# Relational graph layer, then masked multi-head neighbour attention, over 625 nodes

A Trainium2 kernel in raw Bass, and a series of changes to it. Each change is traced through the code, then its result is given.

The five engines run hand-ordered instruction streams on one core, tied together only by counting semaphores. One-hot matmuls first count the edges per destination window into `adjT`; the rows sorted by node type go through their weights, and a ring of units on banks 5 to 7 builds the relational layer, the transposed weights, the mask and the query, key and value operands, many of them split into a high and a low float32r part. Attention then walks one list, `attention`, on the tensor, scalar and vector engines: scores alternate between banks 0-1 and 2-3, `smax` adds the mask and takes the row minimum of the negated scores, `turn` and `fill` transpose the exponentials, `pv` multiplies them by the values, and `rb`, `msg`, `ff` and `out` normalise and project. GPSIMD copies key parts and makes the low message parts, and buffers are reused after waits that cover their last readers.

## The inputs

The reference program's inputs, by name, type and shape:

~~~text
x: float32 [625, 512]
src: int32 [10000]
dst: int32 [10000]
edge_type_3: int32 [10000]
node_type_3: int32 [625]
L0_gnn_W_rel: float32 [3, 512, 512]
L0_gnn_b_rel: float32 [3, 512]
L0_gnn_W_self: float32 [3, 512, 512]
L0_gnn_b_self: float32 [3, 512]
L1_gnn_W_qkv: float32 [1536, 512]
L1_gnn_b_qkv: float32 [1536]
L1_gnn_W_ff: float32 [512, 512]
L1_gnn_b_ff: float32 [512]
~~~

## The kernel

This version passes the check below. Parts that the changes do not touch are left out, as marked.

~~~python
from contextlib import ExitStack
import concourse.bass as bass
from concourse import mybir
F32 = mybir.dt.float32
F32R = mybir.dt.float32r
F16 = mybir.dt.float16
F8 = mybir.dt.float8e4
U32 = mybir.dt.uint32
I32 = mybir.dt.int32
ALU = mybir.AluOpType
ACT = mybir.ActivationFunctionType
AX = mybir.AxisListType
P = 128
BIG = 1.0e30
EPS = 1e-5
EXACT16 = 2048
def gnn_kernel(nc, x_d, src_d, dst_d, etype_d, ntype_d, wrel_d, brel_d, wself_d, bself_d,
               wqkv_d, bqkv_d, wff_d, bff_d, out_d):
    N, D = x_d.shape
    E = src_d.shape[0]
    R = wrel_d.shape[0]
    T = wself_d.shape[0]
    DK = 64
    H = D // DK
    KD = D // P
    NT = -(-N // P)
    NP = NT * P
    LAST = N - (NT - 1) * P
    EVEN = LAST // 16 * 16
    EL = 125
    EC = E // EL
    WIN = 32
    NW = NP // WIN
    G, F = 6, 1
    PIPE_FROM, PIPE_OVER = 8, 11
    HALF = NP // 2
    SORTED = NT + T - 1
    SP = SORTED * P
    KEYS = NT * R * WIN
    SCALE = float(DK) ** -0.5
    BG = 32
    BROWS = 2 * BG + R + T
    NS, NPR = 3, 6
    assert (N, D, E, R, T) == (625, 512, 10000, 3, 3) and EC * EL == E
    with ExitStack() as ctx:
        def sb(name, shape, dt):
            return ctx.enter_context(nc.sbuf_tensor(name, shape, dt))
        def sem(name):
            return ctx.enter_context(nc.semaphore(name))
        xs = sb("xs", [P, NT, D], F32)
        ident = sb("ident", [P, P], F32)
        ident_r = sb("ident_r", [P, P], F32R)
        ident16 = sb("ident16", [P, P], F16)
        bhl = sb("bhl", [BROWS, D], F32R)
        bv_rows = sb("bv_rows", [P, D], F32)
        bff_rows = sb("bff_rows", [P, D], F32)
        ybuf = sb("ybuf", [P, 2, D], F32)
        edges_i = sb("edges_i", [EC, 3, EL], I32)
# ... lines 59 to 70 left out
        cover = ybuf[0:NW, 1, 0:3 * EC].rearrange("w (k c) -> w k c", k=3)
        win_c = sb("win_c", [NW, 4], F32)
        type_base = sb("type_base", [P, T + 1], F32)
        tile_off = sb("tile_off", [1, 2, 8], F32)
        tile_off_i = sb("tile_off_i", [1, 8], I32)
        place_u = sb("place_u", [P, NT], U32)
        stats = sb("stats", [P, NT, 6], F32)
        mv = sb("mv", [P, 2, NT, 2], F32)
        rstd = sb("rstd", [P, 2, NT, 2], F32)
        warm = sb("warm", [P, 2], F32)
        shift = sb("shift", [P, 2, NT], F32)
        eps_c = sb("eps_c", [P, 1], F32)
        mask_add = sb("mask_add", [P, NT, NP], F32)
        neg_max = sb("neg_max", [P, NT, H], F32)
        denom = sb("denom", [P, NT, H], F32)
        recip = sb("recip", [P, 2, H], F32)
        norm = sb("norm", [P, H], F32)
        Z_BYTES = 2 * KD * NP * 4
        W_BYTES = 2 * KD * D * 4
        RAW_BYTES = KD * D * 4
        ctx.enter_context(nc.sbuf_tensor("arena", [P, 167936 // 4], F32))
        arena0 = nc.sbuf_base - 167936
        def place(name, offset, shape, dt):
            return nc.alloc_sbuf_tensor_at(name, shape, dt, offset=arena0 + offset)
# ... lines 95 to 117 left out
        pick_iota = place("pick_iota", o_r4 + 57248, [EC, NW, G], F32)
        tiles_i = place("tiles_i", o_r4 + 57728, [EC, 2, EL], I32)
        mcount = place("mcount", o_r4 + 39040, [P, 2, 512], F32)
        edges_f = place("edges_f", o_r4 + 58752, [EC, 3, EL], F32)
        below = place("below", o_r4 + 60256, [P, P], F32)
        ones = place("ones", o_r4 + 60768, [P, P], F32)
        bounds = place("bounds", o_r4 + 64000, [1, 3, 32], I32)
        bounds_f = place("bounds_f", o_r4 + 64384, [1, 4, 32], F32)
        tile_iota = place("tile_iota", o_r4 + 61280, [P, 8], F32)
        full = place("full", o_r4 + 61312, [P, NT], F32)
        above = place("above", o_r4 + 61344, [P, T, NT], F32)
        place_f = place("place_f", o_r4 + 61408, [P, NT, T], F32)
        place_n = place("place_n", o_r4 + 61472, [P, NT], F32)
        zero_rows = place("zero_rows", o_ss, [P, D], F32)
# ... lines 132 to 147 left out
        sorted_d = nc.dram_tensor("sorted_rows", [SP, D], F32, kind="Internal").ap()
        self_d = nc.dram_tensor("self_rows", [SP, D], F32, kind="Internal").ap()
        norm_hl = place("norm_hl", o_r4 + 35328, [P, 2, H, DK], F32R)
        banks = ctx.enter_context(nc.psum_tensor("banks", [P, 8, 512], F32))
# ... lines 152 to 223 left out
        def z_units(r):
            return [("z", r, dt, half) for dt in range(KD) for half in range(2)]
# ... lines 226 to 244 left out
        number = {u: n for n, u in enumerate(ring)}
        def bank(u):
            return banks[:, 5 + number[u] % 3, :]
        pipe_side = {w: [] for w in range(NW)}
# ... lines 249 to 253 left out
        def pipe_bank(u):
            return banks[:, 2 + pipe_no[u] % 3, :]
# ... lines 256 to 258 left out
        def m_cols(part):
            return (0, 4 * P) if part == 0 else (4 * P, P)
        TURN, PV, RB, FF, FF_STEP = 3.2, 2.8, 10.8, 2.2, 0.3
# ... lines 262 to 266 left out
            placed += [(at, "turn", f), (at + 0.1, "fill", f)]
        pv_at = [turn_at[((2 * n + 2) * NT - 1) // 4] + PV for n in range(NT * KD)]
        placed += [(pv_at[n // 2 * 2 + 1], "pv", n) for n in range(NT * KD)]
        for it in range(NT):
            msg_at = max(pv_at[(it + 1) * KD - 1], it * H + RB) + 0.1
            placed += [((it + 1) * H, "norm", it), (it * H + RB, "rb", it)]
            if it < NT - 1:
                placed += [(msg_at, "msg", it * KD + a) for a in range(KD)]
                placed += [(msg_at + FF + FF_STEP * kt, "ff", it * KD + kt) for kt in range(KD)]
                placed.append((msg_at + FF + FF_STEP * (KD - 1) + 0.1, "out", it))
            else:
                pair_at = [max(pv_at[it * KD + a // 2 * 2 + 1], it * H + RB) + 0.1 for a in range(KD)]
                placed += [(pair_at[a], "msg", it * KD + a) for a in range(KD)]
                placed += [(pair_at[-1] + FF_STEP * kt, "ff", it * KD + kt) for kt in range(KD)]
                placed.append((pair_at[-1] + FF_STEP * KD, "out", it))
        attention = [(kind, n) for _, kind, n in sorted(placed, key=lambda step: step[0])]
        KCOPY = [(a, hh) for a in range(KD) for hh in range(2)]
        KCOPY_DVE = [(a, 1) for a in range(KD - 2, KD)]
        KCOPY_POOL = [c for c in KCOPY if c not in KCOPY_DVE]
        def pv_place(it, a):
            return banks[:, 4, a * P:(a + 1) * P] if it < NT - 1 else banks[:, a, 0:P]
        def split_count(n):
            return 4 * min(n, KD) + 2 * max(n - KD, 0)
        WINDOW_CHUNKS, PICK, PICKED, BOUNDS, EDGE_KEYS, MASKS, BIASES = 3, 6, 7, 10, 11, 14, 16
        BIASES_IN = 9 * 16
        FILLS = 25
        b_raw = ybuf[0:BROWS, 0, :]
        block = ctx.enter_context(nc.Block())
        @block.sync
        def _(sp):
# ... lines 297 to 304 left out
            def self_weights(t):
                sp.dma_start(w_self[:, t * KD * D:(t + 1) * KD * D].rearrange("p (k n) -> p k n", k=KD),
                             wself_d[t].rearrange("(k p) n -> p k n", p=P)).then_inc(s_wself[t], 16)
            self_weights(0)
            sp.wait_ge(s_scat, 16 * NT)
            for half, (t0, t1) in enumerate(((0, 2), (2, SORTED))):
                sp.dma_start(hs[:, t0:t1, :], sorted_d[t0 * P:t1 * P, :].rearrange("(t p) d -> p t d", p=P)
                             ).then_inc(s_hs[half], 16)
            self_weights(1)
            self_weights(2)
# ... lines 315 to 339 left out
        def _(pool):
            nc.gpsimd.memset(ntype_i[:], 0).then_inc(s_fill, 1)
            nc.gpsimd.memset(xs[:, NT - 1, :], 0.0).then_inc(s_fill, 1)
            nc.gpsimd.memset(ident[:], 0.0).then_inc(s_fill, 1)
            pool.wait_ge(s_fill, 3)
            nc.gpsimd.affine_select(out=ident[:], in_=ident[:], compare_op=ALU.not_equal, fill=1.0, base=0,
# ... lines 346 to 354 left out
            nc.gpsimd.memset(picked[:], 0.0).then_inc(s_fill, 1)
            nc.gpsimd.iota(iota[:], [[1, KEYS]], base=1, channel_multiplier=0,
                           allow_small_or_imprecise_dtypes=True).then_inc(s_fill, 1)
            nc.gpsimd.memset(edge_keys[:], 0.0).then_inc(s_fill, 1)
            pool.wait_ge(s_fill, 4)
            nc.gpsimd.tensor_copy(ident16[:], ident[:]).then_inc(s_fill, 1)
            nc.gpsimd.tensor_copy(ident_r[:], ident[:]).then_inc(s_ident, 1)
            nc.gpsimd.memset(zero_rows[:], 0.0).then_inc(s_fill, 1)
            nc.gpsimd.memset(ones[:], 1.0).then_inc(s_fill, 1)
            nc.gpsimd.memset(type_base[:], 0.0).then_inc(s_fill, 1)
            nc.gpsimd.iota(tile_iota[:], [[1, 8]], base=0, channel_multiplier=0,
                           allow_small_or_imprecise_dtypes=True).then_inc(s_fill, 1)
            nc.gpsimd.iota(full[:], [[P, NT]], base=0, channel_multiplier=0,
# ... lines 368 to 378 left out
            def weights_lo(q, kt):
                pool.wait_ge(s_whi, q + 1)
                nc.gpsimd.tensor_tensor(w_hl[q % 2][:, 1, kt], raw[q % 2][:, kt],
                                        w_hl[q % 2][:, 0, kt].bitcast(F32), ALU.subtract).then_inc(s_wlo, 1)
            pool.wait_ge(s_place, 1)
            pool.wait_ge(s_zero, 16)
# ... lines 385 to 401 left out
            for n, u in enumerate(m_units):
# ... lines 403 to 406 left out
                nc.gpsimd.tensor_tensor(mask_add[:, it, c0:c0 + cn], mask_add[:, it, c0:c0 + cn],
                                        mlog[:, n % 2, 0:cn], ALU.subtract).then_inc(s_mask, 1)
            for kt in range(KD):
                weights_lo(2, kt)
# ... lines 411 to 414 left out
            pool.wait_ge(s_xb, NT)
            for n, (a, hh) in enumerate(KCOPY_POOL):
                pool.wait_ge(s_qk, split_count(a + 1))
                if n:
                    pool.wait_ge(s_kcl, n)
                me, other = 64 * hh, 64 - 64 * hh
                nc.gpsimd.tensor_copy(k_lo[other:other + 64, 2 * a + hh, :],
                                      k_lo[me:me + 64, 2 * a + hh, :].bitcast(F32)).then_inc(s_kcl, 1)
            pool.wait_ge(s_kcl, len(KCOPY_POOL))
            for n in range(NT * KD):
                it, a = divmod(n, KD)
                pool.wait_ge(s_mhi, n + 1)
                nc.gpsimd.tensor_tensor(msgT[:, it % 2, 1, a], msg_f[:, a], msgT[:, it % 2, 0, a].bitcast(F32),
                                        ALU.subtract).then_inc(s_mlo, 1)
        @block.scalar
        def _(act):
# ... lines 431 to 441 left out
            def weights_hi(q):
                act.wait_ge(s_raw[q % 2], 16 * (q // 2 + 1))
                if q < 2:
                    act.wait_ge(s_pipe, len(pipe))
                else:
                    act.wait_ge(s_gemm, q - 1)
                nc.scalar.activation(w_hl[q % 2][:, 0], raw[q % 2][:], ACT.Copy).then_inc(s_whi, 1)
            def standard_deviation(layer, t0, t1, count):
                act.wait_ge(s_var, count)
                nc.scalar.activation(rstd[:, layer, t0:t1, 0], mv[:, layer, t0:t1, 1], ACT.Sqrt,
                                     bias=eps_c[:]).then_inc(s_std, 1)
            def store_window(w):
                act.wait_ge(s_slot, G * (w + 1))
                nc.scalar.activation(adjT[:, :, :, w * WIN:(w + 1) * WIN],
                                     banks[:, w % 2, 0:NT * R * WIN].rearrange("p (t r i) -> p t r i", t=NT, r=R),
                                     ACT.Copy).then_inc(s_adj, 1)
            act.wait_ge(s_fill, FILLS)
            nc.scalar.activation(warm[:, 0:1], eps_c[:], ACT.Sqrt)
            act.wait_ge(s_x, 48)
            act.dma_start(sorted_d.rearrange("(t p) d -> p t d", p=P),
                          zero_rows[:].unsqueeze(1).broadcast_to([P, SORTED, D])).then_inc(s_zero, 16)
            store_window(0)
            standard_deviation(0, 0, NT, 1)
            act.wait_ge(s_factor, 1)
            def rows0(it):
                nc.scalar.activation(in0[:, it, :], xs[:, it, :], ACT.Relu, bias=shift[:, 0, it:it + 1],
                                     scale=rstd[:, 0, it, 1:2]).then_inc(s_y0, 1)
            def h16_hi(it):
                act.wait_ge(s_y0, it + 1)
                nc.scalar.activation(h16[:, 0, it, :], in0[:, it, :], ACT.Copy).then_inc(s_h16hi, 1)
            for it in range(NT):
                rows0(it)
            act.dma_start(bv_rows[:], bqkv_d[2 * D:3 * D].partition_broadcast(P)).then_inc(s_bias, 16)
            act.dma_start(bff_rows[:], bff_d.partition_broadcast(P)).then_inc(s_bias, 16)
            def unit_part(u):
# ... lines 477 to 495 left out
                        act.wait_ge(s_mask, len(m_units))
                    to = wqkvT[:, 0, kt, g * D:(g + 1) * D] if g < 3 else wffT[:, 0, kt, :]
                    ins = nc.scalar.activation(to, bank(u), ACT.Copy)
                else:
                    _, a, half = u
                    n = a if kind == "k" else KD + a
                    if n == 0:
                        act.wait_ge(s_keys, BIASES)
                    if n >= 2:
                        act.wait_ge(s_qk, split_count(n - 1))
                    ins = nc.scalar.activation(qk_f[:, n % 2, half * HALF:(half + 1) * HALF], bank(u)[:, 0:HALF],
                                               ACT.Identity, bias=bqk[:, n:n + 1],
                                               scale=-SCALE if kind == "q" else 1.0)
                ins.then_inc(s_uhi, 1)
            def pipe_copy(u):
                kind, t = u
                act.wait_ge(s_pipe, pipe_no[u] + 1)
                if kind == "turn":
                    to = hsT[:, t % 4]
                    if t >= 4:
                        act.wait_ge(s_pipe, pipe_no[("self", t - 4)] + 1)
                    ins = nc.scalar.activation(to, pipe_bank(u).rearrange("p (k i) -> p k i", k=KD), ACT.Copy)
                else:
                    ins = nc.scalar.activation(hs[:, t, :], pipe_bank(u), ACT.Copy)
                ins.then_inc(s_pcopy, 1)
            for w in range(NW):
# ... lines 522 to 525 left out
                if w == 4:
                    act.wait_ge(s_bias, BIASES_IN)
                    nc.scalar.activation(bhl[:], b_raw, ACT.Copy).then_inc(s_bhi, 1)
                if 9 <= w < 9 + NT:
                    h16_hi(w - 9)
            weights_hi(0)
            n_ln = 0
            for u in schedule:
# ... lines 534 to 544 left out
                if u[0] == "ln":
# ... lines 546 to 548 left out
                    if it >= 2:
                        act.wait_ge(s_unit, number[("h2T", it - 2, 0)] + 1)
                    nc.scalar.activation(ybuf[:, it % 2, :], xs[:, it, :], ACT.Identity, bias=shift[:, 1, it:it + 1],
                                         scale=rstd[:, 1, it, 1:2]).then_inc(s_y, 1)
# ... lines 553 to 557 left out
                unit_part(u)
                if u[0] == "k" and u[2] == 1:
                    a = u[1]
                    for hh in range(2):
                        me, other = 64 * hh, 64 - 64 * hh
                        act.wait_ge(s_qk, 4 * a + hh + 1)
                        nc.scalar.activation(k_hi[other:other + 64, 2 * a + hh, :],
                                             k_hi[me:me + 64, 2 * a + hh, :].bitcast(F32), ACT.Copy
                                             ).then_inc(s_kcp, 1)
                if u[0] == "q" and u[2] == 1:
                    a = u[1]
                    act.wait_ge(s_uhi, act_done[u])
                    for hh in range(2):
                        me = 64 * hh
                        nc.scalar.activation(q_st[me:me + 64, 2 * a + hh, :], qk_f[me:me + 64, (KD + a) % 2, :],
                                             ACT.Copy).then_inc(s_qhi, 1)
            for step in attention:
                kind, n = step
                if kind == "exp":
                    it, h = divmod(n, H)
                    act.wait_ge(s_smax, n + 1)
                    if n >= NPR:
                        act.wait_ge(s_tr, -(-(n - NPR + 1) * NT // 4))
# ... lines 581 to 583 left out
                elif kind == "fill" and n % 2 == 0:
                    act.wait_ge(s_tr, n + 1)
                    if 4 * n + 3 >= NT * H:
                        act.wait_ge(s_pv, (4 * n + 3 - NT * H) // (2 * NT) + 1)
                    nc.scalar.activation(pT[:, 4 * n % (NT * H):4 * n % (NT * H) + 4, :],
                                         banks[:, 5 + n % 2, :].rearrange("p (s i) -> p s i", s=4), ACT.Copy
                                         ).then_inc(s_pta, 1)
                elif kind == "rb":
                    act.wait_ge(s_rb, n + 1)
                    if n >= 1:
                        act.wait_ge(s_msg, KD * n)
                    nc.scalar.activation(r_sb[:], banks[:, 7, :].rearrange("p (a i) -> p a i", a=KD), ACT.Copy
                                         ).then_inc(s_rsb, 1)
                elif kind == "msg":
                    it, a = divmod(n, KD)
                    act.wait_ge(s_msg, n + 1)
                    if it >= 2:
                        act.wait_ge(s_ff, it - 1)
                    nc.scalar.activation(msgT[:, it % 2, 0, a], msg_f[:, a], ACT.Copy).then_inc(s_mhi, 1)
        @block.vector
        def _(dve):
            links = [0]
            def chain(ins):
                links[0] += 1
                ins.then_inc(s_chain, 1)
                dve.wait_ge(s_chain, links[0])
            nc.vector.memset(b_raw, 0.0).then_inc(s_b0, 1)
            dve.wait_ge(s_dst, 16)
            nc.vector.tensor_reduce(chunk_mm[:, 0:1], edges_i[:, 1, :], AX.X, ALU.min).then_inc(s_keys, 1)
            nc.vector.tensor_reduce(chunk_mm[:, 1:2], edges_i[:, 1, :], AX.X, ALU.max).then_inc(s_keys, 1)
            nc.vector.tensor_scalar(tiles_i[:, 1, :], edges_i[:, 1, :], 5, None, ALU.arith_shift_right)
            dve.wait_ge(s_edges, 32)
# ... lines 616 to 620 left out
            def statistics(layer, it):
                chain(nc.vector.bn_stats(stats[:, it, :], xs[:, it, :]))
                return nc.vector.bn_aggr(mv[:, layer, it, :], stats[:, it, :])
# ... lines 624 to 639 left out
            nc.vector.scalar_tensor_tensor(out=edges_f[:, 0, :], in0=tiles_i[:, 0, :], scalar=-float(P),
                                           in1=edges_i[:, 0, :], op0=ALU.mult, op1=ALU.add).then_inc(s_keys, 1)
            nc.vector.tensor_scalar(edges_f[:, 1, :], edges_f[:, 1, :], 1.0, None, ALU.add).then_inc(s_keys, 1)
            dve.wait_ge(s_prep, 2)
# ... lines 644 to 649 left out
            def window_bounds():
                dve.wait_ge(s_prep, 4)
                brow = banks[0:1, 3, 0:2 * NW]
                chain(nc.vector.tensor_copy(bounds_f[:, 0:2, 0:NW], brow.rearrange("p (b w) -> p b w", b=2)))
                chain(nc.vector.scalar_tensor_tensor(out=bounds_f[:, 2, 0:NW], in0=bounds_f[:, 0, 0:NW], scalar=1.0,
                                                     in1=bounds_f[:, 1, 0:NW], op0=ALU.add, op1=ALU.max))
                chain(nc.vector.tensor_tensor(bounds_f[:, 3, 0:NW], bounds_f[:, 2, 0:NW], bounds_f[:, 0, 0:NW],
                                              ALU.subtract))
                chain(nc.vector.tensor_reduce(bounds_f[:, 3, NW:NW + 1], bounds_f[:, 3, 0:NW], AX.X, ALU.max))
                nc.vector.tensor_copy(bounds[:, 2, 0:NW + 1], bounds_f[:, 3, 0:NW + 1]).then_inc(s_keys, 1)
                nc.vector.tensor_copy(bounds[:, 0, 0:NW], bounds_f[:, 0, 0:NW]).then_inc(s_keys, 1)
                nc.vector.tensor_copy(bounds[:, 1, 0:NW], bounds_f[:, 2, 0:NW]).then_inc(s_keys, 1)
            def chunk_keys():
                nc.vector.tensor_copy(edge_keys[0:EL, :, 0:EC], banks[0:EL, 2, 192:192 + 2 * EC]
                                      .rearrange("p (k c) -> p k c", k=2)).then_inc(s_keys, 1)
            def node_types():
                dve.wait_ge(s_nodes, 32)
                nc.vector.tensor_copy(ntype_f[:], ntype_i[:]).then_inc(s_type, 1)
            def type_masks():
                dve.wait_ge(s_prep, 5)
                for t in range(T):
                    nc.vector.tensor_scalar(type_mask[:, :, t], banks[:, 4, 400:400 + NT], float(t), None,
                                            ALU.is_equal).then_inc(s_type, 1)
# ... lines 673 to 685 left out
            def tile_types():
                chain(nc.vector.tensor_scalar(tile_off[:, 0, :], tile_iota[0:1, :], type_base[0:1, 1:2], None,
                                              ALU.is_ge))
                chain(nc.vector.scalar_tensor_tensor(out=tile_off[:, 1, :], in0=tile_iota[0:1, :],
                                                     scalar=type_base[0:1, 2:3], in1=tile_off[:, 0, :],
                                                     op0=ALU.is_ge, op1=ALU.add))
                nc.vector.tensor_scalar(tile_off_i[:], tile_off[:, 1, :], float(KD * D), None, ALU.mult
                                        ).then_inc(s_place, 1)
            def masks():
                dve.wait_ge(s_fill, FILLS)
                dve.wait_ge(s_type, 1 + T)
                for g in range(3):
                    nc.vector.tensor_copy(mask6[:, :, g * BG + R:g * BG + R + T], type_mask[:]
                                          ).then_inc(s_keys, 1)
            def biases():
                dve.wait_ge(s_prep, 7)
                nc.vector.tensor_copy(bqk[:, 0:KD], banks[:, 5, KD:2 * KD]).then_inc(s_keys, 1)
                nc.vector.tensor_scalar(bqk[:, KD:2 * KD], banks[:, 5, 0:KD], -SCALE, None, ALU.mult
                                        ).then_inc(s_keys, 1)
            def factors(layer, t0, t1):
                chain(nc.vector.reciprocal(rstd[:, layer, t0:t1, 1], rstd[:, layer, t0:t1, 0]))
                nc.vector.scalar_tensor_tensor(out=shift[:, layer, t0:t1], in0=mv[:, layer, t0:t1, 0], scalar=-1.0,
                                               in1=rstd[:, layer, t0:t1, 1], op0=ALU.mult, op1=ALU.mult
                                               ).then_inc(s_factor, 1)
            def one_hots(to_row, to_key, row, key, w):
                nc.vector.tensor_scalar(to_row, iota[:, 0:P], -1.0, row, ALU.add, ALU.is_equal)
                return key_one_hot(to_key, key, w)
            def key_one_hot(to_key, key, w):
                return nc.vector.tensor_scalar(to_key, iota[:], float(KEYS * w), key, ALU.add, ALU.is_equal)
            def hot_group(w):
                par = w % 2
                if w >= 2:
                    dve.wait_ge(s_slot, G * (w - 1))
                nc.vector.tensor_tensor(row_hot[:, par], iota[:, 0:P].unsqueeze(1).broadcast_to([P, G, P]),
                                        picked_row[:, w * G:(w + 1) * G].unsqueeze(2).broadcast_to([P, G, P]),
                                        ALU.is_equal)
                for k in range(G):
                    n = w * G + k
                    key_one_hot(key_hot[:, par, k, :], picked[:, 1, n:n + 1], w).then_inc(s_hot, 1)
            def all_groups():
                with dve.If(widest > G):
                    dve.wait_ge(s_adj, NW)
                    for w in range(NW):
# ... lines 729 to 741 left out
                        nc.vector.tensor_tensor(
                            adjT_res[:, :, :, w * WIN:(w + 1) * WIN], counts, adjT[:, :, :, w * WIN:(w + 1) * WIN],
                            ALU.subtract, saturate=False).then_inc(s_stored, 1)
                nc.vector.engine_nop().then_inc(s_whole, 1)
            def unit_part(u):
# ... lines 747 to 757 left out
                elif kind == "cnt":
# ... lines 759 to 762 left out
                    nc.vector.tensor_tensor(cnt6[lo_rows, cols], b[lo_rows, 0:HALF],
                                            cnt6[lo_rows, cols].bitcast(F32), ALU.subtract).then_inc(s_ufree, 1)
                elif kind == "z":
                    _, r, dt, half = u
# ... lines 767 to 770 left out
                elif kind == "wt":
                    _, g, kt = u
                    to = (lambda part: wqkvT[:, part, kt, g * D:(g + 1) * D]) if g < 3 else \
                         (lambda part: wffT[:, part, kt, :])
                    nc.vector.tensor_tensor(to(1), b, to(0).bitcast(F32), ALU.subtract).then_inc(s_ufree, 1)
                elif kind == "m":
                    _, it, part = u
# ... lines 778 to 783 left out
                    nc.vector.tensor_scalar(mask_add[:, it, c0:c0 + cn], b[:, 0:cn], 0.0, BIG,
                                            ALU.is_equal, ALU.mult).then_inc(s_ufree, 1)
                elif kind == "v":
                    jt = u[1]
# ... lines 788 to 797 left out
            def split_q(a):
                f = qk_f[:, (KD + a) % 2, :]
                for hh in range(2):
                    me, other = 64 * hh, 64 - 64 * hh
                    dve.wait_ge(s_qhi, 2 * a + hh + 1)
                    nc.vector.tensor_tensor(q_st[other:other + 64, 2 * a + hh, :], f[me:me + 64],
                                            q_st[me:me + 64, 2 * a + hh, :].bitcast(F32), ALU.subtract
                                            ).then_inc(s_qk, 1)
            def split_k(a):
                f = qk_f[:, a % 2, :]
                for hh in range(2):
                    me = 64 * hh
                    nc.vector.tensor_copy(k_hi[me:me + 64, 2 * a + hh, :], f[me:me + 64]).then_inc(s_qk, 1)
                for hh in range(2):
                    me = 64 * hh
                    dve.wait_ge(s_qk, 4 * a + hh + 1)
                    nc.vector.tensor_tensor(k_lo[me:me + 64, 2 * a + hh, :], f[me:me + 64],
                                            k_hi[me:me + 64, 2 * a + hh, :].bitcast(F32), ALU.subtract
                                            ).then_inc(s_qk, 1)
                    if (a, hh) in KCOPY_DVE:
                        other = 64 - 64 * hh
                        dve.wait_ge(s_qk, 4 * a + hh + 3)
                        nc.vector.tensor_copy(k_lo[other:other + 64, 2 * a + hh, :],
                                              k_lo[me:me + 64, 2 * a + hh, :].bitcast(F32)).then_inc(s_kcd, 1)
            dve.wait_ge(s_keys, PICKED)
            dve.wait_ge(s_fill, 11)
            chain(nc.vector.tensor_scalar(picked_row[:], picked[:, 0, :], 1.0, None, ALU.add))
            node_types()
            hot_group(0)
            type_masks()
# ... lines 828 to 844 left out
            for w in range(NW):
# ... lines 846 to 854 left out
                if w == 10:
                    dve.wait_ge(s_bhi, 1)
                    nc.vector.tensor_tensor(bhl[BG:BG + R + T, :], b_raw[BG:BG + R + T, :],
                                            bhl[BG:BG + R + T, :].bitcast(F32), ALU.subtract).then_inc(s_blo, 1)
            all_groups()
            for u in schedule:
# ... lines 861 to 875 left out
            for step in attention:
                kind, n = step
                if kind == "smax":
# ... lines 879 to 884 left out
                    nc.vector.tensor_tensor_reduce(
                        s_sb[:, n % NS, :].rearrange("p (a j) -> p a j", a=2), banks[:, c:c + 2, 0:HALF],
                        mask_add[:, it, :].rearrange("p (a j) -> p a j", a=2), 1.0, 3.0e38, ALU.add, ALU.min,
                        neg_max[:, it, h:h + 1]).then_inc(s_smax, 1)
                    if n == 1:
                        split_q(KD - 1)
                elif kind == "fill" and n % 2 == 1:
                    dve.wait_ge(s_tr, n + 1)
                    if 4 * n + 3 >= NT * H:
                        dve.wait_ge(s_pv, (4 * n + 3 - NT * H) // (2 * NT) + 1)
                    nc.vector.tensor_copy(pT[:, 4 * n % (NT * H):4 * n % (NT * H) + 4, :],
                                          banks[:, 5 + n % 2, :].rearrange("p (s i) -> p s i", s=4)
                                          ).then_inc(s_ptd, 1)
                elif kind == "norm":
                    dve.wait_ge(s_exp, H * (n + 1))
                    if n >= 1:
                        dve.wait_ge(s_rb, n)
                    chain(nc.vector.reciprocal(recip[:, n % 2, :], denom[:, n, :]))
                    chain(nc.vector.scalar_tensor_tensor(out=norm[:], in0=neg_max[:, n, :], scalar=BIG / 2,
                                                         in1=recip[:, n % 2, :], op0=ALU.is_lt, op1=ALU.mult))
                    spread = norm[:].unsqueeze(2).broadcast_to([P, H, DK])
                    chain(nc.vector.tensor_copy(norm_hl[:, 0], spread))
                    nc.vector.tensor_tensor(norm_hl[:, 1], spread, norm_hl[:, 0].bitcast(F32),
                                            ALU.subtract).then_inc(s_norm, 1)
                elif kind == "msg":
                    it, a = divmod(n, KD)
                    if it == NT - 1:
                        dve.wait_ge(s_pv, n + 1)
                    elif a == 0:
                        dve.wait_ge(s_pv, KD * (it + 1))
                    if a == 0:
                        dve.wait_ge(s_rsb, it + 1)
                    if it >= 1:
                        dve.wait_ge(s_mlo, n + 1 - KD)
                    nc.vector.tensor_tensor(msg_f[:, a], pv_place(it, a), r_sb[:, a],
                                            ALU.mult).then_inc(s_msg, 1)
                elif kind == "out":
                    dve.wait_ge(s_ff, n + 1)
                    dve.wait_ge(s_xb, n + 1)
                    if n >= 2:
                        dve.wait_ge(s_out[n % 2], 16 * (n // 2))
# ... lines 926 to 928 left out
        def _(pe):
            mm = nc.tensor.matmul
            PASSES = ((0, 0), (0, 1), (1, 0))
# ... lines 932 to 938 left out
            mm(banks[0:EC, 3, 64:64 + NW], win_c[:, 2:3].broadcast_to([NW, EC]), ident[0:NW, 0:NW], start=True,
               stop=True, skip_group_check=True).then_inc(s_prep, 1)
            pe.wait_ge(s_keys, PICK)
            for k in range(2):
# ... lines 943 to 953 left out
            pe.wait_ge(s_keys, PICKED)
            nc.tensor.transpose(banks[:, 4, 400:400 + NT], ntype_f[:], ident[0:NT, 0:NT]).then_inc(s_prep, 1)
            pe.sem_inc(s_taken, F)
            filled = pe.alloc_register(name="filled_pe")
            pe.reg_mov(filled, F)
            def first_chunks(w):
                if w >= 2:
                    pe.wait_ge(s_adj, w - 1)
                for k in range(G):
                    pe.wait_ge(s_hot, w * G + k + 1)
                    mm(banks[:, w % 2, 0:KEYS], row_hot[:, w % 2, k, :], key_hot[:, w % 2, k, :],
                       start=(k == 0), stop=True, skip_group_check=True).then_inc(s_slot, 1)
            first_chunks(0)
            pe.wait_ge(s_type, 1 + T)
# ... lines 968 to 975 left out
            def all_chunks():
                with pe.If(widest > G):
                    pe.wait_ge(s_adj, NW)
                    for w in range(NW):
# ... lines 980 to 984 left out
                        with pe.Fori(0, count, F):
                            pe.wait_ge(s_further, pe.snap(filled, min_val=1, max_val=1 << 20))
                            pe.reg_add(filled, filled, F)
                            for k in range(F):
                                mm(banks[:, w % 2, 0:KEYS], further_row[:, k, :], further_key[:, k, :],
                                   start=False, stop=True, skip_group_check=True).then_inc(s_taken, 1)
                        mm(banks[:, w % 2, 500:501], ident16[:], ident16[:, 0:1], start=False, stop=True,
                           skip_group_check=True).then_inc(s_again, 1)
            def pipe_unit(u):
                kind, t = u
# ... lines 995 to 997 left out
                if kind == "turn":
                    pe.wait_ge(s_hs[0 if t < 2 else 1], 16)
                    for kt in range(KD):
                        ins = nc.tensor.transpose(pipe_bank(u)[:, kt * P:(kt + 1) * P], hs[:, t, kt * P:(kt + 1) * P],
# ... lines 1002 to 1009 left out
            def take_bank(u):
                if number[u] == 0:
                    pe.wait_ge(s_keys, BIASES)
                if number[u] >= 3:
                    pe.wait_ge(s_ufree, number[u] - 2)
            def unit(u):
# ... lines 1016 to 1054 left out
                    def add(adj, pick, start, stop):
                        for n, (p, jt) in enumerate(pick):
                            ins = mm(b[:, 0:HALF], h16[:, p, jt, feats], adj[:, jt, r, cols],
                                     start=(start and n == 0), stop=(stop and n == len(pick) - 1),
                                     skip_group_check=True)
                        return ins
# ... lines 1061 to 1068 left out
                    def add(adj, pick, start, stop):
                        for n, (r, jt) in enumerate(pick):
                            rows = (jt - tiles[0]) * P
                            ins = mm(b[:, rows:rows + P], adj[:, jt, r, it * P:(it + 1) * P], ident16[:],
                                     start=(start and n == 0), stop=(stop and n == len(pick) - 1),
                                     skip_group_check=True)
                        return ins
# ... lines 1076 to 1083 left out
                    for o in range(4):
                        ins = nc.tensor.transpose(b[:, o * P:(o + 1) * P], raw[q % 2][:, o, kt * P:(kt + 1) * P],
                                                  ident[:])
                elif kind in ("q", "k"):
                    _, a, half = u
                    o = (0 if kind == "q" else D) + a * P
                    if u == ("k", 0, 0):
                        pe.wait_ge(s_ufree, number[("h2T", NT - 1, 0)] + 1)
                    n = 0
                    for kt in range(KD):
                        for pw, ph in PASSES:
                            ins = mm(b[:, 0:HALF], wqkvT[:, pw, kt, o:o + P],
                                     h2T[:, ph, kt, half * HALF:(half + 1) * HALF],
                                     start=(n == 0), stop=(n == 3 * KD - 1))
                            n += 1
                else:
                    pe.wait_ge(s_ufree, number[("h2T", u[1], 0)] + 1)
                    ins = gemm(b, h2T, u[1], wqkvT, 2 * D, D)
                ins.then_inc(s_unit, 1)
            def gemm(to, lhs, it, weights, c0, cn, start=True):
                n = 0
                for kt in range(KD):
                    for pl, pw in PASSES:
                        ins = mm(to, lhs[:, pl, kt, it * P:(it + 1) * P], weights[:, pw, kt, c0:c0 + cn],
                                 start=(start and n == 0), stop=(n == 3 * KD - 1), skip_group_check=True)
                        n += 1
                return ins
# ... lines 1111 to 1147 left out
            for step in attention:
                kind, n = step
                if kind == "score":
                    it, h = divmod(n, H)
                    if n < H and n % 2 == 0:
                        pe.wait_ge(s_qk, split_count(KD + n // 2 + 1))
                        pe.wait_ge(s_qhi, 2 * (n // 2 + 1))
                    if n == 0:
                        pe.wait_ge(s_kcp, 2 * KD)
                        pe.wait_ge(s_kcl, len(KCOPY_POOL))
                        pe.wait_ge(s_kcd, len(KCOPY_DVE))
                    if n >= 2:
                        pe.wait_ge(s_smax, n - 1)
                    for half in range(2):
                        cols = slice(half * HALF, (half + 1) * HALF)
                        for p, k in enumerate((k_hi, k_lo)):
                            ins = mm(banks[:, 2 * (n % 2) + half, 0:HALF], q_st[:, h, it * P:(it + 1) * P],
                                     k[:, h, cols], start=(p == 0), stop=(p == 1))
                    ins.then_inc(s_sc, 1)
                elif kind == "turn":
                    pe.wait_ge(s_exp, (4 * n + 3) // NT + 1)
                    if n == 0:
                        pe.wait_ge(s_ufree, len(ring))
                    if n >= 2:
                        pe.wait_ge(s_pta if n % 2 == 0 else s_ptd, n // 2)
                    for i in range(4):
                        h, jt = divmod(4 * n + i, NT)
                        ins = nc.tensor.transpose(banks[:, 5 + n % 2, i * P:(i + 1) * P],
                                                  p_sb[:, h % NPR, jt * P:(jt + 1) * P], ident[:])
                    ins.then_inc(s_tr, 1)
                elif kind == "pv":
                    it, a = divmod(n, KD)
                    f = ((2 * n + 2) * NT - 1) // 4
                    pe.wait_ge(s_pta, (f + 2) // 2)
                    pe.wait_ge(s_ptd, (f + 1) // 2)
                    if a == 0 and it == NT - 1:
                        pe.wait_ge(s_smax, NT * H)
                    elif a == 0 and it >= 1:
                        pe.wait_ge(s_msg, KD * it)
                    for jt in range(NT):
                        for hh in range(2):
                            s = ((2 * n + hh) * NT + jt) % (NT * H)
                            h = 2 * a + hh
                            ins = mm(pv_place(it, a)[64 * hh:64 * hh + 64],
                                     v_sb[:, jt, h * DK:(h + 1) * DK], pT[:, s, :],
                                     start=(jt == 0), stop=(jt == NT - 1), skip_group_check=True)
                    ins.then_inc(s_pv, 1)
                elif kind == "rb":
                    pe.wait_ge(s_norm, n + 1)
                    if n >= 1:
                        pe.wait_ge(s_fin, n)
                    if n == 0:
                        pe.wait_ge(s_ident, 1)
                    for a in range(KD):
                        for p in range(2):
                            ins = mm(banks[:, 7, a * P:(a + 1) * P],
                                     norm_hl[:, p, 2 * a:2 * a + 2, :].rearrange("p h d -> p (h d)"),
                                     ident_r[:], start=(a == 0 and p == 0), stop=(p == 1), skip_group_check=True)
                    ins.then_inc(s_rb, 1)
                elif kind == "ff":
                    it, kt = divmod(n, KD)
                    pe.wait_ge(s_mlo, n + 1)
                    if kt == 0:
                        pe.wait_ge(s_rsb, it + 1)
# ... lines 1212 to 1215 left out
                    if kt == KD - 1:
                        ins.then_inc(s_ff, 1)
def load_bounds(eng, nc, bounds, row, nw, last):
    _, values = nc.values_load_multi_w_load_instructions(
        bounds[0:1, row, 0:nw], engines=(eng.engine,), min_val=0, max_val=last,
        skip_runtime_bounds_check_because="the vector engine clamped them")
    return values
INPUTS = ["x", "src", "dst", "edge_type_3", "node_type_3", "L0_gnn_W_rel", "L0_gnn_b_rel", "L0_gnn_W_self",
          "L0_gnn_b_self", "L1_gnn_W_qkv", "L1_gnn_b_qkv", "L1_gnn_W_ff", "L1_gnn_b_ff"]
def kernel(**inputs):
# ... lines 1226 to 1230 left out
    for name in INPUTS:
        a = np.ascontiguousarray(inputs[name])
        arrays[f"in_{name}_dram"] = a
        args.append(nc.dram_tensor(f"in_{name}_dram", a.shape, mybir.dt.from_np(a.dtype), kind="ExternalInput").ap())
    shape = inputs["x"].shape
    args.append(nc.dram_tensor("out_0_dram", shape, F32, kind="ExternalOutput").ap())
# ... lines 1237 to 1240 left out
~~~

## The check

Each version is built for the chip and then run in the instruction-level simulator with its race detector on. The run must end, and the outputs must be finite and agree with the reference within bounds. A version can fail by a data race (a PSUM bank conflict among them), a semaphore race, a deadlock, NaN or inf, wrong values, a read of memory that it has not written, or a refusal by the build. The simulator fills memory that was never written with NaN and refuses most reads of bytes that still belong to an earlier tile.

## Change 1, to the kernel above

~~~diff
--- before.py
+++ after.py
@@ -34,6 +34,8 @@
     G, F = 6, 1
     PIPE_FROM, PIPE_OVER = 8, 11
     HALF = NP // 2
+    NK = N + N % 2
+    KEY_COLS = (HALF, NK - HALF)
     SORTED = NT + T - 1
     SP = SORTED * P
     KEYS = NT * R * WIN
@@ -418,8 +420,8 @@
                 if n:
                     pool.wait_ge(s_kcl, n)
                 me, other = 64 * hh, 64 - 64 * hh
-                nc.gpsimd.tensor_copy(k_lo[other:other + 64, 2 * a + hh, :],
-                                      k_lo[me:me + 64, 2 * a + hh, :].bitcast(F32)).then_inc(s_kcl, 1)
+                nc.gpsimd.tensor_copy(k_lo[other:other + 64, 2 * a + hh, 0:NK],
+                                      k_lo[me:me + 64, 2 * a + hh, 0:NK].bitcast(F32)).then_inc(s_kcl, 1)
             pool.wait_ge(s_kcl, len(KCOPY_POOL))
             for n in range(NT * KD):
                 it, a = divmod(n, KD)
@@ -499,11 +501,12 @@
                 else:
                     _, a, half = u
                     n = a if kind == "k" else KD + a
+                    cn = KEY_COLS[half] if kind == "k" else HALF
                     if n == 0:
                         act.wait_ge(s_keys, BIASES)
                     if n >= 2:
                         act.wait_ge(s_qk, split_count(n - 1))
-                    ins = nc.scalar.activation(qk_f[:, n % 2, half * HALF:(half + 1) * HALF], bank(u)[:, 0:HALF],
+                    ins = nc.scalar.activation(qk_f[:, n % 2, half * HALF:half * HALF + cn], bank(u)[:, 0:cn],
                                                ACT.Identity, bias=bqk[:, n:n + 1],
                                                scale=-SCALE if kind == "q" else 1.0)
                 ins.then_inc(s_uhi, 1)
@@ -561,8 +564,8 @@
                     for hh in range(2):
                         me, other = 64 * hh, 64 - 64 * hh
                         act.wait_ge(s_qk, 4 * a + hh + 1)
-                        nc.scalar.activation(k_hi[other:other + 64, 2 * a + hh, :],
-                                             k_hi[me:me + 64, 2 * a + hh, :].bitcast(F32), ACT.Copy
+                        nc.scalar.activation(k_hi[other:other + 64, 2 * a + hh, 0:NK],
+                                             k_hi[me:me + 64, 2 * a + hh, 0:NK].bitcast(F32), ACT.Copy
                                              ).then_inc(s_kcp, 1)
                 if u[0] == "q" and u[2] == 1:
                     a = u[1]
@@ -804,21 +807,21 @@
                                             q_st[me:me + 64, 2 * a + hh, :].bitcast(F32), ALU.subtract
                                             ).then_inc(s_qk, 1)
             def split_k(a):
-                f = qk_f[:, a % 2, :]
+                f = qk_f[:, a % 2, 0:NK]
                 for hh in range(2):
                     me = 64 * hh
-                    nc.vector.tensor_copy(k_hi[me:me + 64, 2 * a + hh, :], f[me:me + 64]).then_inc(s_qk, 1)
+                    nc.vector.tensor_copy(k_hi[me:me + 64, 2 * a + hh, 0:NK], f[me:me + 64]).then_inc(s_qk, 1)
                 for hh in range(2):
                     me = 64 * hh
                     dve.wait_ge(s_qk, 4 * a + hh + 1)
-                    nc.vector.tensor_tensor(k_lo[me:me + 64, 2 * a + hh, :], f[me:me + 64],
-                                            k_hi[me:me + 64, 2 * a + hh, :].bitcast(F32), ALU.subtract
+                    nc.vector.tensor_tensor(k_lo[me:me + 64, 2 * a + hh, 0:NK], f[me:me + 64],
+                                            k_hi[me:me + 64, 2 * a + hh, 0:NK].bitcast(F32), ALU.subtract
                                             ).then_inc(s_qk, 1)
                     if (a, hh) in KCOPY_DVE:
                         other = 64 - 64 * hh
                         dve.wait_ge(s_qk, 4 * a + hh + 3)
-                        nc.vector.tensor_copy(k_lo[other:other + 64, 2 * a + hh, :],
-                                              k_lo[me:me + 64, 2 * a + hh, :].bitcast(F32)).then_inc(s_kcd, 1)
+                        nc.vector.tensor_copy(k_lo[other:other + 64, 2 * a + hh, 0:NK],
+                                              k_lo[me:me + 64, 2 * a + hh, 0:NK].bitcast(F32)).then_inc(s_kcd, 1)
             dve.wait_ge(s_keys, PICKED)
             dve.wait_ge(s_fill, 11)
             chain(nc.vector.tensor_scalar(picked_row[:], picked[:, 0, :], 1.0, None, ALU.add))
@@ -1087,13 +1090,14 @@
                 elif kind in ("q", "k"):
                     _, a, half = u
                     o = (0 if kind == "q" else D) + a * P
+                    cn = KEY_COLS[half] if kind == "k" else HALF
                     if u == ("k", 0, 0):
                         pe.wait_ge(s_ufree, number[("h2T", NT - 1, 0)] + 1)
                     n = 0
                     for kt in range(KD):
                         for pw, ph in PASSES:
-                            ins = mm(b[:, 0:HALF], wqkvT[:, pw, kt, o:o + P],
-                                     h2T[:, ph, kt, half * HALF:(half + 1) * HALF],
+                            ins = mm(b[:, 0:cn], wqkvT[:, pw, kt, o:o + P],
+                                     h2T[:, ph, kt, half * HALF:half * HALF + cn],
                                      start=(n == 0), stop=(n == 3 * KD - 1))
                             n += 1
                 else:
@@ -1159,9 +1163,9 @@
                     if n >= 2:
                         pe.wait_ge(s_smax, n - 1)
                     for half in range(2):
-                        cols = slice(half * HALF, (half + 1) * HALF)
+                        cols = slice(half * HALF, half * HALF + KEY_COLS[half])
                         for p, k in enumerate((k_hi, k_lo)):
-                            ins = mm(banks[:, 2 * (n % 2) + half, 0:HALF], q_st[:, h, it * P:(it + 1) * P],
+                            ins = mm(banks[:, 2 * (n % 2) + half, 0:KEY_COLS[half]], q_st[:, h, it * P:(it + 1) * P],
                                      k[:, h, cols], start=(p == 0), stop=(p == 1))
                     ins.then_inc(s_sc, 1)
                 elif kind == "turn":
~~~

The change computes, copies and multiplies only the first `NK` key columns of `qk_f`, `k_hi` and `k_lo`, so the second half of each score fills `KEY_COLS[1]` columns of its bank. Two things are to be checked: whether columns `KEY_COLS[1]` to `HALF` of banks 1 and 3, which `smax` still reads, hold finite, masked values, and whether every reader of `k_hi` and `k_lo` stays within `0:NK`.

`NK` is 626 and `KEY_COLS` is (320, 306), so a score writes columns 0 to 305 of bank 1 or 3, while `smax` reads up to 319. `first_chunks` filled bank 1 over `0:KEYS`, 480 columns. Bank 3 is a `pipe_bank`: a `turn` writes 4·128 columns there, and a `self` result is copied out 512 wide. All of it is finite. By the Trainium skill's page "PSUM — Partial Sum Buffer", a starting matmul clears bits, and bytes it does not write keep their old, readable data. These 14 columns are keys 626 to 639, which no edge has as source. Their count is 0, `mask_add` holds `BIG`, and a finite leftover vanishes in 1e30. A row without any edge gets factor 0 from `ALU.is_lt`.

The score matmuls read key columns `0:320` and `320:626`. ACT fills the same columns of `qk_f`; `split_k` writes the `me` rows over `0:NK`; ACT's eight `k_hi` copies, GPSIMD's six and DVE's two `k_lo` copies fill the other rows over `0:NK`. Score 0 waits for `s_kcp` 8, `s_kcl` 6 and `s_kcd` 2. Query units keep all 640 columns for `split_q`.

Verdict: it passes the check.

Result: the version passed the check.

## Change 2, to the kernel above

~~~diff
--- before.py
+++ after.py
@@ -270,15 +270,9 @@
         for it in range(NT):
             msg_at = max(pv_at[(it + 1) * KD - 1], it * H + RB) + 0.1
             placed += [((it + 1) * H, "norm", it), (it * H + RB, "rb", it)]
-            if it < NT - 1:
-                placed += [(msg_at, "msg", it * KD + a) for a in range(KD)]
-                placed += [(msg_at + FF + FF_STEP * kt, "ff", it * KD + kt) for kt in range(KD)]
-                placed.append((msg_at + FF + FF_STEP * (KD - 1) + 0.1, "out", it))
-            else:
-                pair_at = [max(pv_at[it * KD + a // 2 * 2 + 1], it * H + RB) + 0.1 for a in range(KD)]
-                placed += [(pair_at[a], "msg", it * KD + a) for a in range(KD)]
-                placed += [(pair_at[-1] + FF_STEP * kt, "ff", it * KD + kt) for kt in range(KD)]
-                placed.append((pair_at[-1] + FF_STEP * KD, "out", it))
+            placed += [(msg_at, "msg", it * KD + a) for a in range(KD)]
+            placed += [(msg_at + FF + FF_STEP * kt, "ff", it * KD + kt) for kt in range(KD)]
+            placed.append((msg_at + FF + FF_STEP * (KD - 1) + 0.1, "out", it))
         attention = [(kind, n) for _, kind, n in sorted(placed, key=lambda step: step[0])]
         KCOPY = [(a, hh) for a in range(KD) for hh in range(2)]
         KCOPY_DVE = [(a, 1) for a in range(KD - 2, KD)]
~~~

The change places the last tile's `msg`, `ff` and `out` steps in `attention` by the same formula as the other tiles, dropping the per-pair `pair_at` placement. Two things are to be checked: whether every semaphore the moved steps wait on is raised by a step no engine has queued behind them, and whether banks 0 to 3 keep the last tile's `pv` results until its `msg` steps read them.

Turns run in number order, as the wait of `fill` n for `s_tr` n + 1 requires. `pv` 16 to 19 stand at `pv_at[17]` and `pv_at[19]`, the latter `turn_at[49] + PV`; fill 49 stands at `turn_at[49]` + 0.1. The new `msg_at` lies at least 0.1 past both `pv_at[19]` and `rb` 4's key, 42.8, so every fill, `pv` and `rb` is ahead of the moved steps. `msg` waits for `s_pv` 17 to 20, `s_rsb` 5 and `s_mlo` 13 to 16, the last from tile 3. ACT's half waits for DVE's `s_msg` and for `s_ff` 3, from tile 2. `ff` follows by 2.2, and `out` stands 0.1 behind the last `ff`. In the other direction, `rb` waits no further than `s_msg` 16 and `s_fin` 4, so it needs no moved step.

`pv_place(4, a)` is `banks[:, a, 0:P]`. `pv` 16 waits for `s_smax` 40, when all forty scores have been computed and read. After that `turn` uses banks 5 and 6 and `rb` bank 7, to which the waits on `s_rsb` and `s_fin` tie `ff` as well. Banks 0 to 3 keep their sums, and each `msg` n of the last tile waits for `s_pv` n + 1 before it reads.

Verdict: it passes the check.

Result: the version passed the check.

## Change 3, on top of change 1

~~~diff
--- before.py
+++ after.py
@@ -820,8 +820,8 @@
                     if (a, hh) in KCOPY_DVE:
                         other = 64 - 64 * hh
                         dve.wait_ge(s_qk, 4 * a + hh + 3)
-                        nc.vector.tensor_copy(k_lo[other:other + 64, 2 * a + hh, 0:NK],
-                                              k_lo[me:me + 64, 2 * a + hh, 0:NK].bitcast(F32)).then_inc(s_kcd, 1)
+                        nc.vector.tensor_copy(k_lo[other:other + 64, 2 * a + hh, 0:N],
+                                              k_lo[me:me + 64, 2 * a + hh, 0:N].bitcast(F32)).then_inc(s_kcd, 1)
             dve.wait_ge(s_keys, PICKED)
             dve.wait_ge(s_fill, 11)
             chain(nc.vector.tensor_scalar(picked_row[:], picked[:, 0, :], 1.0, None, ALU.add))
~~~

The change narrows the vector engine's copy of `k_lo` into the `other` 64 partitions, made for the `KCOPY_DVE` heads, from `NK` columns to `N`. Two things are to be checked: whether column `N` of those `k_lo` rows holds written, finite bytes when the score matmul reads it, and whether `mask_add` keeps that column's score out of `neg_max` and the exponentials.

`KCOPY_DVE` is [(2, 1), (3, 1)], that is heads 5 and 7, with `me` 64 and `other` 0. `split_k` writes rows 64 to 127 of their `k_lo` over 626 columns. The narrowed copy fills rows 0 to 63 with columns 0 to 624 only. The other six heads are copied by GPSIMD over `0:NK`, so scores 0 to 4 find every column. Score 5 then reads head 5: its second half takes `slice(320, 626)` of `k_lo` on all 128 rows, because `q_st` carries the query's high part on one 64 rows and the remainder on the other. `s_kcd` has reached 2, but a count of copies says nothing of their width. Column 625 of rows 0 to 63 was not written as `k_lo`, so the read meets the NaN fill or another tensor's bytes, and the check refuses either.

In `mask_add`, column 625 has count 0 and holds `BIG`, which swallows a finite score of ordinary size before the minimum. That addition runs on DVE after the matmul, so it cannot excuse the operand read. With finite leftover bytes a chip would give the same softmax; what is broken is the simulator's rule.

Verdict: it reads memory that it has not written, or goes out of bounds.

Result: the version read memory that it had not written, or went out of bounds.

~~~text
RuntimeError: Attempt to read data for sbuf tensor k_lo_91 (id: 86) accessed memory that's potentially conflicting with
  - raw0_57 (line 96, 
~~~

## Change 4, on top of change 1

~~~diff
--- before.py
+++ after.py
@@ -420,8 +420,8 @@
                 if n:
                     pool.wait_ge(s_kcl, n)
                 me, other = 64 * hh, 64 - 64 * hh
-                nc.gpsimd.tensor_copy(k_lo[other:other + 64, 2 * a + hh, 0:NK],
-                                      k_lo[me:me + 64, 2 * a + hh, 0:NK].bitcast(F32)).then_inc(s_kcl, 1)
+                nc.gpsimd.tensor_copy(k_lo[other:other + 64, 2 * a + hh, 0:N],
+                                      k_lo[me:me + 64, 2 * a + hh, 0:N].bitcast(F32)).then_inc(s_kcl, 1)
             pool.wait_ge(s_kcl, len(KCOPY_POOL))
             for n in range(NT * KD):
                 it, a = divmod(n, KD)
~~~

The change narrows the GPSIMD copy of `k_lo` into the `other` 64 partitions, made for the `KCOPY_POOL` heads, from `NK` columns to `N`. Two things are to be checked: whether `mask_add` makes the softmax independent of the score in column `N`, and whether that column of the copied `k_lo` rows holds written, finite bytes for each of those heads when the score matmul reads it.

The `m` units sum `adj` over the relations, with a tile's sources as columns, and `mask_add` becomes `BIG` where the sum equals 0. Node ids end at 624, so column 625 is 1e30. Added to a finite score of ordinary size it stays 1e30: it loses the minimum to any real neighbour, its exponential is 0, and a row with no neighbour gets factor 0 through `ALU.is_lt`. The softmax does not depend on such a value there.

`KCOPY_POOL` holds six pairs: heads 0, 1, 2, 3, 4 and 6. For head 0 `split_k` writes `k_lo` rows 0 to 63 over 626 columns, and this copy fills rows 64 to 127 over columns 0 to 624. Score 0 waits for `s_kcl` 6, which the six copies still raise. Its first half stays within `0:320`, and its second-half `k_hi` matmul finds all columns. The `k_lo` matmul after it reads `slice(320, 626)` on 128 rows and meets column 625 of rows 64 to 127, which was not written as `k_lo`. The check refuses the NaN fill and a foreign tensor's bytes alike. On a chip a finite leftover would be masked; only the simulator's rule is broken.

Verdict: it reads memory that it has not written, or goes out of bounds.

Result: the version read memory that it had not written, or went out of bounds.

~~~text
RuntimeError: Attempt to read data for sbuf tensor k_lo_91 (id: 86) accessed memory that's potentially conflicting with
  - w_hl1_56 (line 96, 
~~~

## Change 5, to the kernel above

~~~diff
--- before.py
+++ after.py
@@ -916,7 +916,7 @@
                         dve.wait_ge(s_rsb, it + 1)
                     if it >= 1:
                         dve.wait_ge(s_mlo, n + 1 - KD)
-                    nc.vector.tensor_tensor(msg_f[:, a], pv_place(it, a), r_sb[:, a],
+                    nc.vector.tensor_tensor(msg_f[:, a], banks[:, 4, a * P:(a + 1) * P], r_sb[:, a],
                                             ALU.mult).then_inc(s_msg, 1)
                 elif kind == "out":
                     dve.wait_ge(s_ff, n + 1)
@@ -1180,9 +1180,7 @@
                     f = ((2 * n + 2) * NT - 1) // 4
                     pe.wait_ge(s_pta, (f + 2) // 2)
                     pe.wait_ge(s_ptd, (f + 1) // 2)
-                    if a == 0 and it == NT - 1:
-                        pe.wait_ge(s_smax, NT * H)
-                    elif a == 0 and it >= 1:
+                    if a == 0 and it >= 1:
                         pe.wait_ge(s_msg, KD * it)
                     for jt in range(NT):
                         for hh in range(2):
~~~

The change makes every `msg` read bank 4 and makes the last tile's first `pv` wait on `s_msg` instead of `s_smax`, leaving `pv_place` as the matmul's destination. Two things are to be checked: whether the last tile's `pv` results lie in bank 4 when its `msg` reads them, and whether `smax` has finished with any score bank that `pv` writes.

`pv_place` still returns `banks[:, a, 0:P]` when `it` is `NT - 1`, and the matmul still writes through it, so `pv` 16 to 19 put the last tile's sums into banks 0 to 3, columns 0 to 127. Bank 4 was last filled by `pv` 12 to 15, which belong to tile 3. DVE's `msg` 16 to 19 wait for `s_pv` 17 to 20 and `s_rsb` 5, and then read `banks[:, 4, a * P:(a + 1) * P]`. They multiply tile 3's weighted values by tile 4's factors in `r_sb`. The addresses alone fix this, whatever the timing, and the operand is finite and written. Through `msgT` and `ff` it reaches output rows 512 to 624, whose attention messages come from the wrong tile.

`smax` 38 is the last reader of banks 0 and 1, and `smax` 39 of banks 2 and 3. `pv` 16 now waits for `s_msg` 16, raised by tile 3's messages, and for fills up to 42, whose turn needs `s_exp` 35. Its own waits no longer name those two readers, so this guard is weakened as well. The misread bank spoils the values even where the scores were read in time.

Verdict: it gives wrong values.

Result: the version gave wrong values.

~~~text
output 0 (625, 512): relative error 7.233e-02 (under 2e-2 is asked for); farthest at (539, 197): -7.0820794105529785 for -3.271695613861084
~~~
